# A change to a kernel

A Trainium2 kernel in raw Bass. Each change is traced through the code before it is run; then its result is given, and at the end why.

## The inputs

From the reference program:

~~~python
kernel_name = 'mk_cond_resid_d1_seqx_r8_565f58'
_drawn_inputs = setup_inputs
def setup_inputs(seed: int=0):
    np.random.seed(seed)
    _w = jnp.asarray
    def _rec_inputs():
        import jax
        import jax.numpy as jnp
        _rk = jax.random.key(seed)
        x = -0.0003929 + 0.9999 * jax.random.normal(jax.random.fold_in(_rk, 1), (32, 128, 128), jnp.float32)
        _lenS = 128 - jax.random.randint(jax.random.fold_in(_rk, 7), (32,), 0, max(1, 128 // 4) + 1, jnp.int32)
        _lenS2 = 128 - jax.random.randint(jax.random.fold_in(_rk, 8), (32,), 0, max(1, 128 // 4) + 1, jnp.int32)
        itok_B_0_7 = jax.random.randint(jax.random.fold_in(_rk, 11), (32,), 0, 8, jnp.int32)
        return (x, itok_B_0_7)
    x, itok_B_0_7 = _rec_inputs()
    def _L0_cond_setup():
        import jax, jax.numpy as jnp
        import numpy as np
        B, S, D, F = (32, 64, 128, 512)
        R_COMMON, R_DOMAIN, E = (16, 16, 8)
        ALPHA = 2.0
        def _expert_lora(x, expert_ids, Wa, Wb):
            Ab = Wa[expert_ids]
            Bb = Wb[expert_ids]
            low = jnp.einsum('bsd,brd->bsr', x, Ab)
            return ALPHA * jnp.einsum('bsr,bor->bso', low, Bb)
        key = jax.random.key(seed)
        ks = jax.random.split(key, 12)
        sd = lambda k, shape: jax.random.normal(k, shape, dtype=jnp.float32) * (1.0 / np.sqrt(shape[-1]))
        return {'hidden_states': jax.random.normal(ks[0], (B, S, D), dtype=jnp.float32), 'expert_ids': jax.random.randint(ks[1], (B,), 0, E, dtype=jnp.int32), 'wi': sd(ks[2], (F, D)), 'wo': sd(ks[3], (D, F)), 'common_wi_a': sd(ks[4], (R_COMMON, D)), 'common_wi_b': sd(ks[5], (F, R_COMMON)), 'common_wo_a': sd(ks[6], (R_COMMON, F)), 'common_wo_b': sd(ks[7], (D, R_COMMON)), 'experts_wi_a': sd(ks[8], (E, R_DOMAIN, D)), 'experts_wi_b': sd(ks[9], (F, R_DOMAIN)) * jnp.ones((E, 1, 1)) * 0.0 + sd(ks[9], (E, F, R_DOMAIN)), 'experts_wo_a': sd(ks[10], (E, R_DOMAIN, F)), 'experts_wo_b': sd(ks[11], (E, D, R_DOMAIN))}
    _L0_cond_all = _L0_cond_setup()
    _L0_cond_in = {k: v for k, v in _L0_cond_all.items() if k in ('wi', 'wo', 'common_wi_a', 'common_wi_b', 'common_wo_a', 'common_wo_b', 'experts_wi_a', 'experts_wi_b', 'experts_wo_a', 'experts_wo_b')}
    del _L0_cond_all
    return {'x': x, 'itok_B_0_7': itok_B_0_7, 'L0_cond_wi': _L0_cond_in['wi'], 'L0_cond_wo': _L0_cond_in['wo'], 'L0_cond_common_wi_a': _L0_cond_in['common_wi_a'], 'L0_cond_common_wi_b': _L0_cond_in['common_wi_b'], 'L0_cond_common_wo_a': _L0_cond_in['common_wo_a'], 'L0_cond_common_wo_b': _L0_cond_in['common_wo_b'], 'L0_cond_experts_wi_a': _L0_cond_in['experts_wi_a'], 'L0_cond_experts_wi_b': _L0_cond_in['experts_wi_b'], 'L0_cond_experts_wo_a': _L0_cond_in['experts_wo_a'], 'L0_cond_experts_wo_b': _L0_cond_in['experts_wo_b']}
def setup_inputs(seed=0):
    import zlib
    import numpy as np
    out = dict(_drawn_inputs(seed))
    spreads = {}
    factors = {}
    for name, (base, spread) in spreads.items():
        noise = np.random.default_rng([zlib.crc32(name.encode()), seed]).standard_normal(out[name].shape)
        drawn = base * np.exp(spread * noise) if base else spread * noise
        out[name] = jnp.asarray(drawn.astype(out[name].dtype))
    for name, factor in factors.items():
        out[name] = (out[name] * factor).astype(out[name].dtype)
    return out
~~~

## The kernel

This version passes the check below. Lines that stand in the diff are not repeated here, as marked.

~~~python
import concourse.bass as bass
# ... lines 2 to 19 stand in the diff
    ctx = ExitStack()
    with ctx:
        def sb(name, shape, dt):
            return ctx.enter_context(nc.sbuf_tensor(name, shape, dt))
        def bank(name):
            return ctx.enter_context(nc.psum_tensor(name, [128, 512], F32))
# ... lines 26 to 380 stand in the diff
    import numpy as np
    import concourse.bacc as bacc
    from concourse.bass_utils import run_bass_kernel_spmd
# ... lines 384 to 406 stand in the diff
    }
# ... lines 408 to 414 stand in the diff
~~~

## The check

Each version is built for the chip and then run in the instruction-level simulator with its race detector on. The run must end, and the outputs must be finite and agree with the reference within bounds. A version can fail by a data race, a semaphore race, a deadlock, NaN or inf, wrong values, a read of memory that it has not written, or a refusal by the build. The simulator fills memory that was never written with NaN and refuses most reads of bytes that still belong to an earlier tile. The race detector takes semaphore waits and drains, with what follows from them, as order. Queue order serves between TensorE's matmuls and transposes, except in the row-tile case below; on another engine it does not order a compute instruction's write after an earlier compute instruction's read, whatever the distance. It also counts as data races, when nothing orders them, two engines on one PSUM bank and 32-partition quadrant, reads included; two matmuls from different row tiles of one tiling mode into one bank and quadrant; and two Pool instructions in which different Q7 cores both read or both write the same 16 partitions, the cores being counted from each operand's start partition. A wait on an engine's compute instruction covers its earlier compute instructions. Most reads of SBUF or PSUM bytes last written under another tensor's name are refused, padding included.

## Change 1, to the kernel above

~~~diff
--- before.py
+++ after.py
@@ -2,18 +2,17 @@
 import concourse.mybir as mybir
 B, S, D, F, R, E = 32, 128, 128, 512, 16, 8
 ALPHA = 2.0
-ROWS = 4
-GROUPS = B // ROWS
-PAIRS = ROWS // 2
-TOK = ROWS * S
 CH = F // 128
-BLK = 4 * R
+HALF = E // 2
+STACK = (HALF + 1) * R
+UP_AHEAD = 8
+UP_BANKS = 4
+OUT_PAIRS = B // 2
 EPAIRS = E // 2
 FOLD = 3 * 2 * R
 FOLDS = 2 * CH
-P_WI, P_EA, P_MASK, P_END = 0, F, F + E * R, F + E * R + 4
-C_IA, C_IB, C_OA, C_OB, C_END = 0, D, D + F, D + 2 * F, 2 * D + 2 * F
-def build(nc, x_t, x, ids, packed, common, ei_b, eo_a, eo_b, wo_t, out):
+WARM_UP = 6
+def build(nc, x_t, x, ids, wi_t, up_factors, co, eo_a, eo_b, wo_t, out):
     F32, F32R, I32 = mybir.dt.float32, mybir.dt.float32r, mybir.dt.int32
     ALU, ACT = mybir.AluOpType, mybir.ActivationFunctionType
     from contextlib import ExitStack
@@ -26,355 +25,209 @@
         def sem(name):
             return ctx.enter_context(nc.semaphore(name))
         ids_sb = sb("ids_sb", [1, B], I32)
-        xt_sb = sb("xt_sb", [128, GROUPS, TOK], F32)
-        x_sb = sb("x_sb", [128, 2, GROUPS // 2, ROWS, D], F32)
-        packed_sb = sb("packed_sb", [128, P_END], F32)
-        common_sb = sb("common_sb", [R, C_END], F32)
+        xt_sb = sb("xt_sb", [128, B, S], F32)
+        x_sb = sb("x_sb", [128, B, D], F32)
+        wi_sb = sb("wi_sb", [128, F], F32)
+        up_b = sb("up_b", [STACK, 2, F], F32)
+        up_a = sb("up_a", [STACK, 2, HALF, D], F32)
+        co_sb = sb("co_sb", [R, F + D], F32)
         eo_a_sb = sb("eo_a_sb", [FOLD, EPAIRS, F], F32)
         eo_b_sb = sb("eo_b_sb", [FOLD, EPAIRS, 2, D], F32)
         wo_sb = sb("wo_sb", [128, CH, D], F32)
-        ei_b_raw = sb("ei_b_raw", [128, 2, PAIRS, F], F32)
-        w1 = sb("w1", [128, F], F32)
-        w1_hi = sb("w1_hi", [128, F], F32R)
-        w1_lo = sb("w1_lo", [128, F], F32R)
+        w1 = sb("w1", [128, E, F], F32)
+        w2 = sb("w2", [128, E, CH, D], F32)
         wo_common = sb("wo_common", [128, CH, D], F32)
-        eo_a_hi = sb("eo_a_hi", [FOLD, EPAIRS, F], F32R)
-        eo_b_hi = sb("eo_b_hi", [FOLD, EPAIRS, 2, D], F32R)
         fold_a = sb("fold_a", [FOLD, EPAIRS, F], F32R)
         fold_b = sb("fold_b", [FOLD, EPAIRS, 2, D], F32R)
-        w2 = sb("w2", [128, E, CH, D], F32)
-        ea_blocks = sb("ea_blocks", [128, E, 2, R, 4], F32R)
-        pair_a = sb("pair_a", [128, 2, PAIRS, 2, 2 * BLK], F32R)
-        ei_b_hi = sb("ei_b_hi", [128, PAIRS, F], F32R)
-        pair_b = sb("pair_b", [128, 2, PAIRS, F], F32R)
-        x_hi = sb("x_hi", [128, 2, TOK], F32R)
-        x_lo = sb("x_lo", [128, 2, TOK], F32R)
-        low_hi = sb("low_hi", [128, TOK], F32R)
-        low_blocks = sb("low_blocks", [128, 2, PAIRS, 2, S], F32R)
-        hidden = sb("hidden", [128, 2, CH, TOK], F32)
-        out_sb = sb("out_sb", [128, 2, ROWS, D], F32)
-        up_ps = [bank(f"up_ps{c}") for c in range(CH)]
-        low_ps = bank("low_ps")
+        zeros = sb("zeros", [128, 512], F32R)
+        hidden = sb("hidden", [128, UP_AHEAD, CH, S], F32)
+        out_sb = sb("out_sb", [128, 2, 2, D], F32)
+        up_ps = [bank(f"up_ps{k}") for k in range(UP_BANKS)]
         down_ps = [bank(f"down_ps{p}") for p in range(2)]
-        fold_ps = bank("fold_ps")
-        w2_ps = [down_ps[1], fold_ps, down_ps[0]]
-        ids_in, common_in, packed_in = sem("ids_in"), sem("common_in"), sem("packed_in")
-        x0_in, x1_in, xt_in = sem("x0_in"), sem("x1_in"), sem("xt_in")
-        eo_in, wo_in = sem("eo_in"), sem("wo_in")
-        ei_b_in = [[sem(f"ei_b_in{p}{q}") for q in range(PAIRS)] for p in range(2)]
-        w1_product, wo_product, w2_product = sem("w1_product"), sem("wo_product"), sem("w2_product")
-        low_product = sem("low_product")
+        w2_ps = [bank(f"w2_ps{k}") for k in range(2)]
+        ids_in, wi_in, co_in, wo_in = sem("ids_in"), sem("wi_in"), sem("co_in"), sem("wo_in")
+        up_b_in = [sem(f"up_b_in{h}") for h in range(2)]
+        up_a_in = [sem(f"up_a_in{h}") for h in range(2)]
+        eo_a_in, eo_b_in = sem("eo_a_in"), sem("eo_b_in")
+        xt_first_in, xt_rest_in, x_in = sem("xt_first_in"), sem("xt_rest_in"), sem("x_in")
+        w1_product = sem("w1_product")
+        wo_product = sem("wo_product")
+        w2_product = sem("w2_product")
         up_product = sem("up_product")
         down_product = sem("down_product")
-        w1_hi_made, ea_hi_made, eo_hi_made = sem("w1_hi_made"), sem("ea_hi_made"), sem("eo_hi_made")
-        x_hi_made = sem("x_hi_made")
-        ei_b_hi_made = sem("ei_b_hi_made")
-        low_hi_made = sem("low_hi_made")
+        fold_a_rounded, fold_b_rounded = sem("fold_a_rounded"), sem("fold_b_rounded")
         hidden_made = sem("hidden_made")
-        w1_made, w1_lo_made, ea_made = sem("w1_made"), sem("w1_lo_made"), sem("ea_made")
-        wo_common_made, fold_made, w2_made = sem("wo_common_made"), sem("fold_made"), sem("w2_made")
-        x_lo_made = sem("x_lo_made")
-        pair_a_made = sem("pair_a_made")
-        pair_b_made = sem("pair_b_made")
-        low_made = sem("low_made")
+        w1_made = sem("w1_made")
+        wo_common_made = sem("wo_common_made")
+        w2_made = sem("w2_made")
         out_made = sem("out_made")
-        zeroed = sem("zeroed")
-        out_slot = [sem(f"out_slot{p}") for p in range(2)]
-        ea = packed_sb[:, P_EA:P_MASK].rearrange("p (e r) -> p e r", e=E)
-        def minus_one_on(k, rows=slice(0, 128)):
-            return packed_sb[rows, P_MASK + k:P_MASK + k + 1]
-        P1_LOW, B_LOW, FOLD_A_LOW, FOLD_B_LOW = range(4)
+        zeroed, fold_a_made, fold_b_made = sem("zeroed"), sem("fold_a_made"), sem("fold_b_made")
+        stored = [sem(f"stored{p}") for p in range(2)]
         block = ctx.enter_context(nc.Block())
         @block.sync
         def _(sp):
-            sp.dma_start(ids_sb[:, :], ids).then_inc(ids_in, 16)
-            sp.dma_start(common_sb[:, :], common).then_inc(common_in, 16)
-            def gather_ei_b(g, p):
-                for r in range(ROWS):
-                    q = r // 2
-                    e = sp.value_load(ids_sb[0:1, bass.ds(g * ROWS + r, 1)], min_val=0, max_val=E - 1)
-                    src = bass.AP(ei_b.tensor, e * (R * F), [[F, R], [0, 4], [1, F]])
-                    at = BLK * (r % 2)
-                    sp.dma_start(ei_b_raw[at:at + BLK, p, q, :], src).then_inc(ei_b_in[p][q], 16)
-            def store(g, p):
-                sp.wait_ge(out_made, g + 1)
-                sp.dma_start(out[:, bass.ds(g, 1), :, :].rearrange("t g r d -> t (g r) d"),
-                             out_sb[:, p, :, :]).then_inc(out_slot[p], 16)
-            sp.wait_ge(ids_in, 16)
-            gather_ei_b(0, 0)
-            gather_ei_b(1, 1)
+            for h in range(2):
+                sp.dma_start(up_b[:, h, :], up_factors[h, :, 0:F]).then_inc(up_b_in[h], 16)
+                sp.dma_start(up_a[:, h, :, :].rearrange("p e d -> p (e d)"),
+                             up_factors[h, :, F:F + HALF * D]).then_inc(up_a_in[h], 16)
+            sp.dma_start(eo_b_sb[:, :, :, :].rearrange("p a e d -> p (a e d)"),
+                         bass.AP(eo_b.tensor, 0, [[0, 3], [EPAIRS * 2 * D, 2 * R], [1, EPAIRS * 2 * D]]))\
+                .then_inc(eo_b_in, 16)
+            sp.dma_start(eo_a_sb[:, :, :].rearrange("p a f -> p (a f)"),
+                         bass.AP(eo_a.tensor, 0, [[0, 3], [EPAIRS * F, 2 * R], [1, EPAIRS * F]]))\
+                .then_inc(eo_a_in, 16)
+            sp.dma_start(xt_sb[:, 0:UP_AHEAD // 2, :], x_t[:, 0:UP_AHEAD // 2, :]).then_inc(xt_first_in, 16)
+            sp.dma_start(wo_sb[:, :, :], wo_t).then_inc(wo_in, 16)
+            sp.dma_start(xt_sb[:, UP_AHEAD // 2:B, :], x_t[:, UP_AHEAD // 2:B, :]).then_inc(xt_rest_in, 16)
+            sp.dma_start(x_sb[:, :, :], x).then_inc(x_in, 16)
+            with sp.Fori(0, OUT_PAIRS // 2) as i:
+                for p in range(2):
+                    n = i * 2 + p
+                    sp.wait_ge(out_made, n + 1)
+                    sp.dma_start(out[:, bass.ds(n, 1), :, :].rearrange("t n r d -> t (n r) d"),
+                                 out_sb[:, p, :, :]).then_inc(stored[p], 16)
             for p in range(2):
-                sp.dma_start(x_sb[:, p, :, :, :], x[:, p, :, :, :]).then_inc(out_slot[p], 16)
-            sp.wait_ge(pair_b_made, PAIRS)
-            gather_ei_b(2, 0)
-            with sp.Fori(0, (GROUPS - 4) // 2) as i:
-                for k in range(2):
-                    g = i * 2 + (k + 3)
-                    sp.wait_ge(pair_b_made, g * PAIRS - PAIRS)
-                    gather_ei_b(g, 1 - k)
-                    store(g - 3, k)
-            sp.wait_ge(pair_b_made, (GROUPS - 2) * PAIRS)
-            gather_ei_b(GROUPS - 1, 1)
-            for g in range(GROUPS - 4, GROUPS):
-                store(g, g % 2)
-            for p in range(2):
-                sp.wait_ge(out_slot[p], 16 + 16 * (GROUPS // 2))
+                sp.wait_ge(stored[p], 16 * (OUT_PAIRS // 2))
         @block.gpsimd
         def _(pool):
-            for raw, src, n in ((eo_a_sb[:, :, :].rearrange("p a f -> p (a f)"), eo_a, EPAIRS * F),
-                                (eo_b_sb[:, :, :, :].rearrange("p a e d -> p (a e d)"), eo_b, EPAIRS * 2 * D)):
-                pool.dma_start(raw, bass.AP(src.tensor, 0, [[n, 2 * R], [0, 3], [1, n]])).then_inc(eo_in, 16)
-            pool.dma_start(wo_sb[:, :, :], wo_t).then_inc(wo_in, 16)
-            pool.memset(ea_blocks[:, :, 1, :, 0:3].bitcast(F32), 0.0).then_inc(zeroed, 1)
-            pool.memset(low_blocks[:, :, :, :, :].bitcast(F32), 0.0).then_inc(zeroed, 1)
-            def gather_ea(g, p):
-                for r in range(ROWS):
-                    e = pool.value_load(ids_sb[0:1, bass.ds(g * ROWS + r, 1)], min_val=0, max_val=E - 1)
-                    pool.tensor_copy(pair_a[:, p, r // 2, :, BLK * (r % 2):BLK * (r % 2) + BLK],
-                                     ea_blocks[:, bass.ds(e, 1), :, :, :].rearrange("p e w r b -> p (e w) (r b)"))\
-                        .then_inc(pair_a_made, 1)
-            pool.wait_ge(ids_in, 16)
-            pool.wait_ge(zeroed, 2)
-            pool.wait_ge(ea_hi_made, 2)
-            pool.wait_ge(ea_made, 1)
-            gather_ea(0, 0)
-            pool.dma_start(xt_sb[:, 2:GROUPS, :], x_t[:, 2:GROUPS, :]).then_inc(xt_in, 16)
-            gather_ea(1, 1)
-            with pool.Fori(0, (GROUPS - 2) // 2) as i:
-                for k in range(2):
-                    g = i * 2 + (k + 2)
-                    pool.wait_ge(low_product, g - 1)
-                    gather_ea(g, k)
+            pool.memset(zeros[:, :].bitcast(F32), 0.0).then_inc(zeroed, 1)
+            low = slice(2 * 2 * R, 3 * 2 * R)
+            pool.wait_ge(fold_b_rounded, 1)
+            pool.tensor_tensor(fold_b[low, :, :, :].rearrange("p a e d -> p (a e d)"),
+                               eo_b_sb[low, :, :, :].rearrange("p a e d -> p (a e d)"),
+                               fold_b[low, :, :, :].rearrange("p a e d -> p (a e d)"), ALU.subtract)\
+                .then_inc(fold_b_made, 1)
+            low = slice(2 * R, 2 * 2 * R)
+            for h in range(2):
+                cols = slice(h * F // 2, (h + 1) * F // 2)
+                pool.wait_ge(fold_a_rounded, h + 1)
+                pool.tensor_tensor(fold_a[low, :, cols], eo_a_sb[low, :, cols], fold_a[low, :, cols], ALU.subtract)\
+                    .then_inc(fold_a_made, 1)
         @block.scalar
         def _(act):
-            act.dma_start(packed_sb[:, :], packed).then_inc(packed_in, 16)
-            act.dma_start(xt_sb[:, 0, :], x_t[:, 0, :]).then_inc(x0_in, 16)
-            act.dma_start(xt_sb[:, 1, :], x_t[:, 1, :]).then_inc(x1_in, 16)
-            def split_x(g, p, loaded):
-                if loaded is xt_in:
-                    act.wait_ge(up_product, g * CH - CH)
-                act.wait_ge(loaded, 16)
-                act.activation(x_hi[:, p, :], xt_sb[:, bass.ds(g, 1), :].rearrange("p g t -> p (g t)"),
-                               ACT.Copy).then_inc(x_hi_made, 1)
-            def split_ei_b(g, p, nth, first=False):
-                for q in range(PAIRS):
-                    if not first:
-                        act.wait_ge(pair_b_made, g * PAIRS - PAIRS + q + 1)
-                    act.wait_ge(ei_b_in[p][q], nth * 32)
-                    act.activation(ei_b_hi[:, q, :], ei_b_raw[:, p, q, :], ACT.Copy).then_inc(ei_b_hi_made, 1)
-            def split_low(g, first=False):
-                if not first:
-                    act.wait_ge(low_made, g * 2)
-                act.wait_ge(low_product, g + 1)
-                act.activation(low_hi[:, :], low_ps[:, :], ACT.Copy).then_inc(low_hi_made, 1)
-            def relu(g, p, c):
-                act.wait_ge(up_product, g * CH + c + 1)
-                act.activation(hidden[:, p, c, :], up_ps[c][:, :], ACT.Relu).then_inc(hidden_made, 1)
-            def group(g, p, nth=None, loaded=None, prepare=True):
-                if prepare:
-                    split_x(g + 1, 1 - p, loaded)
-                relu(g, p, 0)
-                relu(g, p, 1)
-                if prepare:
-                    split_ei_b(g + 1, 1 - p, nth)
-                    split_low(g + 1)
-                relu(g, p, 2)
-                relu(g, p, 3)
-            split_x(0, 0, x0_in)
-            act.wait_ge(packed_in, 16)
-            act.activation(ea_blocks[:, :, 0, :, 0:3],
-                           ea.rearrange("p e (r o) -> p e r o", o=1).to_broadcast([128, E, R, 3]),
-                           ACT.Copy, scale=ALPHA).then_inc(ea_hi_made, 1)
-            act.activation(ea_blocks[:, :, 1, :, 3], ea, ACT.Copy, scale=ALPHA).then_inc(ea_hi_made, 1)
-            act.wait_ge(w1_made, 1)
-            act.activation(w1_hi[:, :], w1[:, :], ACT.Copy).then_inc(w1_hi_made, 1)
-            act.wait_ge(eo_in, 32)
-            act.activation(eo_a_hi[:, :, :], eo_a_sb[:, :, :], ACT.Copy).then_inc(eo_hi_made, 1)
-            act.activation(eo_b_hi[:, :, :, :], eo_b_sb[:, :, :, :], ACT.Copy).then_inc(eo_hi_made, 1)
-            split_ei_b(0, 0, 1, first=True)
-            split_low(0, first=True)
-            group(0, 0, 1, x1_in)
-            with act.Fori(0, (GROUPS - 2) // 2) as i:
-                group(i * 2 + 1, 1, i + 2, xt_in)
-                group(i * 2 + 2, 0, i + 2, xt_in)
-            group(GROUPS - 1, 1, prepare=False)
+            act.dma_start(wi_sb[:, :], wi_t).then_inc(wi_in, 16)
+            act.dma_start(ids_sb[:, :], ids).then_inc(ids_in, 16)
+            act.dma_start(co_sb[:, :], co).then_inc(co_in, 16)
+            act.wait_ge(eo_b_in, 16)
+            act.activation(fold_b[:, :, :, :].rearrange("p a e d -> p (a e d)"),
+                           eo_b_sb[:, :, :, :].rearrange("p a e d -> p (a e d)"), ACT.Copy).then_inc(fold_b_rounded, 1)
+            act.wait_ge(eo_a_in, 16)
+            for h in range(2):
+                cols = slice(h * F // 2, (h + 1) * F // 2)
+                act.activation(fold_a[:, :, cols], eo_a_sb[:, :, cols], ACT.Copy).then_inc(fold_a_rounded, 1)
+            with act.Fori(0, B // UP_AHEAD) as i:
+                for k in range(UP_AHEAD):
+                    act.wait_ge(up_product, i * UP_AHEAD + (k + 1))
+                    act.activation(hidden[:, k, :, :].rearrange("p c t -> p (c t)"), up_ps[k % UP_BANKS][:, :],
+                                   ACT.Relu).then_inc(hidden_made, 1)
         @block.vector
         def _(dve):
-            def low_part_x(g, p):
-                dve.wait_ge(x_hi_made, g + 1)
-                dve.tensor_tensor(x_lo[:, p, :], xt_sb[:, bass.ds(g, 1), :].rearrange("p g t -> p (g t)"),
-                                  x_hi[:, p, :], ALU.subtract).then_inc(x_lo_made, 1)
-            def blocks_b(g, p):
-                for q in range(PAIRS):
-                    dve.wait_ge(ei_b_hi_made, g * PAIRS + q + 1)
-                    dve.scalar_tensor_tensor(out=pair_b[:, p, q, :], in0=ei_b_hi[:, q, :], scalar=minus_one_on(B_LOW),
-                                             in1=ei_b_raw[:, p, q, :], op0=ALU.mult, op1=ALU.add)\
-                        .then_inc(pair_b_made, 1)
-            def blocks_low(g, p):
-                dve.wait_ge(low_hi_made, g + 1)
-                for h in range(2):
-                    at = slice(BLK * h, BLK * h + BLK)
-                    dve.scalar_tensor_tensor(
-                        out=low_blocks[at, p, :, h, :],
-                        in0=low_hi[at, :].rearrange("p (q h t) -> p q h t", q=PAIRS, h=2)[:, :, h, :],
-                        scalar=minus_one_on(P1_LOW, at),
-                        in1=low_ps[at, :].rearrange("p (q h t) -> p q h t", q=PAIRS, h=2)[:, :, h, :],
-                        op0=ALU.mult, op1=ALU.add).then_inc(low_made, 1)
-            def finish(i, p):
-                g = i * 2 + p
-                dve.wait_ge(out_slot[p], i * 16 + 16)
-                dve.wait_ge(down_product, g + 1)
-                dve.tensor_tensor(out_sb[:, p, :, :].rearrange("p r d -> p (r d)"), down_ps[p][:, :],
-                                  x_sb[:, p, bass.ds(i, 1), :, :].rearrange("p i r d -> p (i r d)"), ALU.add)\
-                    .then_inc(out_made, 1)
-            def add_w2(n):
-                c, e = n // 2, n % 2 * 4
-                dve.wait_ge(w2_product, n + 1)
-                dve.scalar_tensor_tensor(
-                    out=w2[:, e:e + 4, c, :], in0=w2_ps[n % 3][:, :].rearrange("p (e d) -> p e d", e=4), scalar=ALPHA,
-                    in1=wo_common[:, c, :].rearrange("p (o d) -> p o d", o=1).to_broadcast([128, 4, D]),
-                    op0=ALU.mult, op1=ALU.add).then_inc(w2_made, 1)
-            def group(g, p, i):
-                low_part_x(g + 1, 1 - p)
-                blocks_b(g + 1, 1 - p)
-                blocks_low(g + 1, 1 - p)
-                finish(i, 1 - p)
-            dve.wait_ge(packed_in, 16)
-            dve.wait_ge(w1_product, 1)
-            dve.scalar_tensor_tensor(out=w1[:, :], in0=fold_ps[:, :], scalar=ALPHA, in1=packed_sb[:, P_WI:P_EA],
-                                     op0=ALU.mult, op1=ALU.add).then_inc(w1_made, 1)
-            low_part_x(0, 0)
-            dve.wait_ge(ea_hi_made, 1)
-            dve.scalar_tensor_tensor(out=ea_blocks[:, :, 0, :, 3], in0=ea, scalar=ALPHA, in1=ea_blocks[:, :, 0, :, 0],
-                                     op0=ALU.mult, op1=ALU.subtract).then_inc(ea_made, 1)
-            dve.wait_ge(w1_hi_made, 1)
-            dve.tensor_tensor(w1_lo[:, :], w1[:, :], w1_hi[:, :], ALU.subtract).then_inc(w1_lo_made, 1)
-            for n, (made, hi, raw, low_rows) in enumerate(((fold_a[:, :, :], eo_a_hi[:, :, :], eo_a_sb[:, :, :], FOLD_A_LOW),
-                                      (fold_b[:, :, :, :], eo_b_hi[:, :, :, :], eo_b_sb[:, :, :, :], FOLD_B_LOW))):
-                dve.wait_ge(eo_hi_made, n + 1)
-                dve.scalar_tensor_tensor(out=made, in0=hi, scalar=minus_one_on(low_rows, slice(0, FOLD)), in1=raw,
-                                         op0=ALU.mult, op1=ALU.add).then_inc(fold_made, 1)
-            blocks_b(0, 0)
-            dve.wait_ge(zeroed, 2)
-            blocks_low(0, 0)
+            def finish(n, p, reused=True):
+                if reused:
+                    dve.wait_ge(stored[p], (n - p) * 8)
+                dve.wait_ge(down_product, n + 1)
+                dve.tensor_tensor(out_sb[:, p, :, :], down_ps[p][:, 0:2 * D].rearrange("p (r d) -> p r d", r=2),
+                                  x_sb[:, bass.ds(n * 2, 2), :], ALU.add).then_inc(out_made, 1)
+            dve.wait_ge(wi_in, 16)
+            for e in range(E):
+                dve.wait_ge(w1_product, e + 1)
+                dve.scalar_tensor_tensor(out=w1[:, e, :], in0=up_ps[e % UP_BANKS][:, :], scalar=ALPHA, in1=wi_sb[:, :],
+                                         op0=ALU.mult, op1=ALU.add).then_inc(w1_made, 1)
             dve.wait_ge(wo_in, 16)
             dve.wait_ge(wo_product, 1)
             dve.scalar_tensor_tensor(out=wo_common[:, :, :].rearrange("p c d -> p (c d)"), in0=down_ps[0][:, :],
                                      scalar=ALPHA, in1=wo_sb[:, :, :].rearrange("p c d -> p (c d)"),
                                      op0=ALU.mult, op1=ALU.add).then_inc(wo_common_made, 1)
             dve.wait_ge(wo_common_made, 1)
-            for n in range(3):
-                add_w2(n)
-            low_part_x(1, 1)
-            blocks_b(1, 1)
-            blocks_low(1, 1)
-            for n in range(3, FOLDS):
-                add_w2(n)
-            with dve.Fori(0, (GROUPS - 2) // 2) as i:
-                group(i * 2 + 1, 1, i)
-                group(i * 2 + 2, 0, i)
-            finish(GROUPS // 2 - 1, 0)
-            finish(GROUPS // 2 - 1, 1)
+            for n in range(FOLDS):
+                c, e = n // 2, n % 2 * 4
+                dve.wait_ge(w2_product, n + 1)
+                dve.scalar_tensor_tensor(
+                    out=w2[:, e:e + 4, c, :], in0=w2_ps[n % 2][:, :].rearrange("p (e d) -> p e d", e=4), scalar=ALPHA,
+                    in1=wo_common[:, c, :].rearrange("p (o d) -> p o d", o=1).to_broadcast([128, 4, D]),
+                    op0=ALU.mult, op1=ALU.add).then_inc(w2_made, 1)
+            dve.wait_ge(x_in, 16)
+            for n in range(2):
+                finish(n, n, reused=False)
+            with dve.Fori(1, OUT_PAIRS // 2) as i:
+                for p in range(2):
+                    finish(i * 2 + p, p)
         @block.tensor
         def _(pe):
+            def expert(j):
+                return pe.value_load(ids_sb[0:1, bass.ds(j, 1)], min_val=0, max_val=E - 1)
+            def up(j, k, e, first=False):
+                if not first:
+                    pe.wait_ge(hidden_made, j - UP_BANKS + 1)
+                for c in range(CH):
+                    last = pe.matmul(up_ps[k][:, c * S:(c + 1) * S],
+                                     w1[:, bass.ds(e, 1), c * 128:(c + 1) * 128].rearrange("p e f -> p (e f)"),
+                                     xt_sb[:, bass.ds(j, 1), :].rearrange("p j t -> p (j t)"), start=True, stop=True)
+                last.then_inc(up_product, 1)
+            def down(j, k, e, reused=True):
+                p = k // 2 % 2
+                if reused and k % 2 == 0:
+                    pe.wait_ge(out_made, (j - k) // 2 + (k // 2 - 1))
+                pe.wait_ge(hidden_made, j + 1)
+                for c in range(CH):
+                    last = pe.matmul(down_ps[p][:, k % 2 * D:(k % 2 + 1) * D], hidden[:, k, c, :],
+                                     w2[:, bass.ds(e, 1), c, :].rearrange("p e d -> p (e d)"),
+                                     start=(c == 0), stop=(c == CH - 1))
+                if k % 2 == 1:
+                    last.then_inc(down_product, 1)
             def fold_w2(n):
                 if n == 0:
-                    pe.wait_ge(fold_made, 2)
-                elif n == 1:
-                    pe.wait_ge(w1_made, 1)
-                elif n == 2:
-                    pe.wait_ge(wo_common_made, 1)
-                else:
-                    pe.wait_ge(w2_made, n - 2)
+                    pe.wait_ge(fold_b_made, 1)
+                if n % (FOLDS // 2) == 0:
+                    pe.wait_ge(fold_a_made, n // (FOLDS // 2) + 1)
+                if n >= 2:
+                    pe.wait_ge(w2_made, n - 1)
                 for k in range(2):
                     c, pair = n // 2, n % 2 * 2 + k
-                    last = pe.matmul(w2_ps[n % 3][:, k * 2 * D:(k + 1) * 2 * D], fold_a[:, pair, c * 128:(c + 1) * 128],
+                    last = pe.matmul(w2_ps[n % 2][:, k * 2 * D:(k + 1) * 2 * D], fold_a[:, pair, c * 128:(c + 1) * 128],
                                      fold_b[:, pair, :, :].rearrange("p e d -> p (e d)"), start=True, stop=True)
                 last.then_inc(w2_product, 1)
-            def low(g, p, first=False):
-                if not first:
-                    pe.wait_ge(low_made, g * 2)
-                pe.wait_ge(pair_a_made, (g + 1) * ROWS)
-                pe.wait_ge(x_lo_made, g + 1)
-                for q in range(PAIRS):
-                    cols = slice(q * 2 * S, (q + 1) * 2 * S)
-                    pe.matmul(low_ps[:, cols], pair_a[:, p, q, 0, :], x_hi[:, p, cols], start=True, stop=False)
-                    last = pe.matmul(low_ps[:, cols], pair_a[:, p, q, 1, :], x_lo[:, p, cols], start=False, stop=True)
-                last.then_inc(low_product, 1)
-            def up_shared(g, p, c, first=False):
-                if not first:
-                    pe.wait_ge(hidden_made, g * CH - CH + c + 1)
-                cw = slice(c * 128, (c + 1) * 128)
-                pe.matmul(up_ps[c][:, :], w1_hi[:, cw], x_hi[:, p, :], start=True, stop=False)
-                if first and c == 0:
-                    pe.wait_ge(x_lo_made, 1)
-                pe.matmul(up_ps[c][:, :], w1_hi[:, cw], x_lo[:, p, :], start=False, stop=False)
-                if first and c == 0:
-                    pe.wait_ge(w1_lo_made, 1)
-                pe.matmul(up_ps[c][:, :], w1_lo[:, cw], x_hi[:, p, :], start=False, stop=False)
-            def up_expert(g, p, c):
-                if c == 0:
-                    pe.wait_ge(low_made, g * 2 + 2)
-                    pe.wait_ge(pair_b_made, (g + 1) * PAIRS)
-                for q in range(PAIRS):
-                    last = pe.matmul(up_ps[c][:, q * 2 * S:(q + 1) * 2 * S], pair_b[:, p, q, c * 128:(c + 1) * 128],
-                                     low_blocks[:, p, q, :, :].rearrange("p h t -> p (h t)"),
-                                     start=False, stop=(q == PAIRS - 1))
-                last.then_inc(up_product, 1)
-            def down(g, p, r):
-                e = pe.value_load(ids_sb[0:1, bass.ds(g * ROWS + r, 1)], min_val=0, max_val=E - 1)
-                if r == 0:
-                    pe.wait_ge(hidden_made, (g + 1) * CH)
-                for c in range(CH):
-                    last = pe.matmul(down_ps[p][:, r * D:(r + 1) * D], hidden[:, p, c, r * S:(r + 1) * S],
-                                     w2[:, bass.ds(e, 1), c, :].rearrange("p e d -> p (e d)"),
-                                     start=(c == 0), stop=(c == CH - 1))
-                if r == ROWS - 1:
-                    last.then_inc(down_product, 1)
-            def group(g, p, prepare=True):
-                for c in range(CH):
-                    up_shared(g, p, c)
-                    up_expert(g, p, c)
-                if prepare:
-                    low(g + 1, 1 - p)
-                for r in range(ROWS):
-                    down(g - 1, 1 - p, r)
-            pe.wait_ge(common_in, 16)
-            pe.matmul(fold_ps[:, :], common_sb[:, C_IA:C_IB], common_sb[:, C_IB:C_OA], start=True, stop=True)\
-                .then_inc(w1_product, 1)
+            pe.wait_ge(zeroed, 1)
+            for n in range(WARM_UP):
+                pe.matmul(down_ps[0][:, :], zeros[:, 0:128], zeros[:, :], start=True, stop=True)
+            for e in range(E):
+                h = e // HALF
+                if e % HALF == 0:
+                    pe.wait_ge(up_b_in[h], 16)
+                    pe.wait_ge(up_a_in[h], 16)
+                if e >= UP_BANKS:
+                    pe.wait_ge(w1_made, e - UP_BANKS + 1)
+                pe.matmul(up_ps[e % UP_BANKS][:, :], up_a[:, h, e % HALF, :], up_b[:, h, :], start=True, stop=True)\
+                    .then_inc(w1_product, 1)
+            pe.wait_ge(co_in, 16)
             for c in range(CH):
-                last = pe.matmul(down_ps[0][:, c * D:(c + 1) * D], common_sb[:, C_OA + c * 128:C_OA + (c + 1) * 128],
-                                 common_sb[:, C_OB:C_END], start=True, stop=True)
+                last = pe.matmul(down_ps[0][:, c * D:(c + 1) * D], co_sb[:, c * 128:(c + 1) * 128],
+                                 co_sb[:, F:F + D], start=True, stop=True)
             last.then_inc(wo_product, 1)
-            pe.wait_ge(w1_hi_made, 1)
-            pe.wait_ge(x_hi_made, 1)
-            for c in range(CH):
-                up_shared(0, 0, c, first=True)
-            low(0, 0, first=True)
-            for n in range(3):
-                fold_w2(n)
-            for c in range(CH):
-                up_expert(0, 0, c)
-            low(1, 1)
-            folds = [(3, 4), (5, 6), (7,), ()]
-            for c in range(CH):
-                up_shared(1, 1, c)
-                up_expert(1, 1, c)
-                for n in folds[c]:
-                    fold_w2(n)
-            low(2, 0)
             pe.wait_ge(ids_in, 16)
+            pe.wait_ge(w1_made, E)
+            experts = [expert(j) for j in range(UP_AHEAD)]
+            pe.wait_ge(xt_first_in, 16)
+            for j in range(UP_AHEAD):
+                if j == UP_AHEAD // 2:
+                    pe.wait_ge(xt_rest_in, 16)
+                up(j, j % UP_BANKS, experts[j], first=(j < UP_BANKS))
+                if j >= UP_AHEAD // 2:
+                    for n in range((j - UP_AHEAD // 2) * 2, (j - UP_AHEAD // 2) * 2 + 2):
+                        fold_w2(n)
             pe.wait_ge(w2_made, FOLDS)
-            for r in range(ROWS):
-                down(0, 0, r)
-            with pe.Fori(0, (GROUPS - 4) // 2) as i:
-                group(i * 2 + 2, 0)
-                group(i * 2 + 3, 1)
-            group(GROUPS - 2, 0)
-            group(GROUPS - 1, 1, prepare=False)
-            pe.wait_ge(out_made, GROUPS - 2)
-            for r in range(ROWS):
-                down(GROUPS - 1, 1, r)
+            pe.wait_ge(wo_common_made, 1)
+            for j in range(UP_AHEAD - 1):
+                down(j, j, experts[j], reused=(j >= 4))
+            with pe.Fori(1, B // UP_AHEAD) as i:
+                before = expert(i * UP_AHEAD - 1)
+                for k in range(UP_AHEAD):
+                    j = i * UP_AHEAD + k
+                    e = expert(j)
+                    up(j, k % UP_BANKS, e)
+                    down(j - 1, (k - 1) % UP_AHEAD, before)
+                    before = e
+            down(B - 1, UP_AHEAD - 1, expert(B - 1))
 def kernel(x, itok_B_0_7, L0_cond_wi, L0_cond_wo, L0_cond_common_wi_a, L0_cond_common_wi_b,
            L0_cond_common_wo_a, L0_cond_common_wo_b, L0_cond_experts_wi_a, L0_cond_experts_wi_b,
            L0_cond_experts_wo_a, L0_cond_experts_wo_b):
@@ -384,23 +237,28 @@
     def lay(a):
         return np.ascontiguousarray(a)
     x = np.asarray(x)
-    row = np.arange(128)
-    masks = np.stack([np.where(row % n == k, -1.0, 0.0) for n, k in ((4, 1), (4, 2), (3, 1), (3, 2))], 1)
-    masks = masks.astype(np.float32)
-    ei_a = np.asarray(L0_cond_experts_wi_a).reshape(E * R, D)
+    ei_a = np.asarray(L0_cond_experts_wi_a)
+    up_factors = np.zeros((2, STACK, F + HALF * D), np.float32)
+    for h in range(2):
+        up_factors[h, :HALF * R, :F] = np.asarray(L0_cond_experts_wi_b)[h * HALF:(h + 1) * HALF]\
+            .transpose(0, 2, 1).reshape(HALF * R, F)
+        up_factors[h, HALF * R:, :F] = np.asarray(L0_cond_common_wi_b).T
+        for k in range(HALF):
+            cols = slice(F + k * D, F + (k + 1) * D)
+            up_factors[h, k * R:(k + 1) * R, cols] = ei_a[h * HALF + k]
+            up_factors[h, HALF * R:, cols] = np.asarray(L0_cond_common_wi_a)
     eo_a = np.asarray(L0_cond_experts_wo_a).reshape(EPAIRS, 2, R, F).transpose(1, 2, 0, 3)
     by_pair = np.asarray(L0_cond_experts_wo_b).reshape(EPAIRS, 2, D, R)
     eo_b = np.zeros((2, R, EPAIRS, 2, D), np.float32)
     for k in range(2):
         eo_b[k, :, :, k, :] = by_pair[:, k].transpose(2, 0, 1)
     arrays = {
-        "x_t": lay(x.reshape(B * S, D).T).reshape(D, GROUPS, TOK),
-        "x": lay(x.reshape(GROUPS // 2, 2, ROWS, S, D).transpose(3, 1, 0, 2, 4)),
+        "x_t": lay(x.transpose(2, 0, 1)),
+        "x": lay(x.transpose(1, 0, 2)),
         "ids": lay(np.asarray(itok_B_0_7).reshape(1, B)),
-        "packed": lay(np.concatenate([np.asarray(L0_cond_wi).T, ei_a.T, masks], 1)),
-        "common": lay(np.concatenate([np.asarray(L0_cond_common_wi_a), np.asarray(L0_cond_common_wi_b).T,
-                                      np.asarray(L0_cond_common_wo_a), np.asarray(L0_cond_common_wo_b).T], 1)),
-        "ei_b": lay(np.asarray(L0_cond_experts_wi_b).transpose(0, 2, 1)),
+        "wi_t": lay(np.asarray(L0_cond_wi).T),
+        "up_factors": up_factors,
+        "co": lay(np.concatenate([np.asarray(L0_cond_common_wo_a), np.asarray(L0_cond_common_wo_b).T], 1)),
         "eo_a": lay(eo_a.reshape(2 * R, EPAIRS, F)),
         "eo_b": eo_b.reshape(2 * R, EPAIRS, 2, D),
         "wo_t": lay(np.asarray(L0_cond_wo).T.reshape(CH, 128, D).transpose(1, 0, 2)),
@@ -408,7 +266,7 @@
     nc = bacc.Bacc("TRN2", target_bir_lowering=False, num_devices=1)
     args = [nc.dram_tensor(n, a.shape, mybir.dt.from_np(a.dtype), kind="ExternalInput").ap()
             for n, a in arrays.items()]
-    args.append(nc.dram_tensor("out", (S, GROUPS, ROWS, D), mybir.dt.float32, kind="ExternalOutput").ap())
+    args.append(nc.dram_tensor("out", (S, OUT_PAIRS, 2, D), mybir.dt.float32, kind="ExternalOutput").ap())
     build(nc, *args)
     result = run_bass_kernel_spmd(nc, [arrays], core_ids=[0])
     return lay(result.results[0]["out"].reshape(S, B, D).transpose(1, 0, 2))
~~~

### Trace

1. Hunks in order.
 - Constants: groups of four rows give way to single rows. HALF=4, STACK=80, UP_AHEAD=8, UP_BANKS=4, OUT_PAIRS=16, FOLD=96, WARM_UP=6.
 - Buffers: new `up_b`, `up_a`, `zeros`, `co_sb`, `wi_sb`; reshaped `w1`, `hidden`, `xt_sb`, `x_sb`, `out_sb`. Banks: `up_ps` x4, `down_ps` x2, `w2_ps` x2.
 - Semaphores: one per load, plus `fold_*_rounded`, `fold_*_made`, `stored`.
 - Sync: loads and stores. Pool: one memset and three subtractions. Scalar: rounding and Relu. Vector: `w1`, `wo_common`, `w2`, outputs. Tensor: warm-up, `w1`, common, up, folds, down.
 - Host: new layouts and an output of (S,16,2,D).

2. Space. The large tiles are 16 KiB each: `xt_sb`, `x_sb`, `w1`, `w2`, `hidden`, 80 KiB together. The rest are `eo_a_sb`, `fold_a` (8 each), `up_b`, `up_a`, `eo_b_sb`, `fold_b` (4 each) and small ones, roughly 47 KiB. About 127 KiB is far under the limit. The banks come to 4+2+2=8, exactly PSUM.

3. Does the `w1` product use the right rows? `up_factors[h]` holds 64 expert rows and 16 common rows. Columns after F place expert k's A in its own 16 rows and common A in the last 16; everything else is host zero. K=80, output [128 d, 512 f], then `ALPHA * ps + wi`. Both DMAs fill all 80 rows, and PE waits for both semaphores per half. For e=4, `w1_made >= 1` covers the read of bank 0; for e=7, 4 covers bank 3. The values are right.

4. Is `down_ps[0]` safe early? Six warm-ups write it, then four common matmuls of K=16, all on PE from row 0, in issue order. DVE reads after `wo_product`, and `down` starts after `wo_common_made >= 1`. `zeros` is written before the warm-up by `zeroed`. This ordering holds.

5. Fold operands. The source `[[0, 3], [n, 32], [1, n]]` puts three copies at rows 0–31, 32–63, 64–95. Scalar rounds all 96 rows. Pool then turns `fold_b[64:96]` and `fold_a[32:64]` into residuals. The sum is hi·hi + lo·hi + hi·lo, as wanted. The in-place Pool operand has the same addresses for in1 and output. `fold_a_rounded >= h+1` gates each half; PE waits `fold_a_made` 1 at n=0 (columns 0–255, c=0,1) and 2 at n=4 (c=2,3). Pool's read of `eo_b_sb` follows the DMA through Scalar's wait.

6. `w2_ps[n%2]`: n=2 waits `w2_made >= 1`, n=7 waits 6, the right readers. Expert index `n%2*4` with pair `n%2*2+k` agrees, and the zero blocks of `eo_b` separate the two experts of a pair. DVE reads `wo_common` only after its own semaphore.

7. Up and hidden. Trip j=4 waits `hidden_made >= 1` (bank 0's j=0); j=8 waits 5; j=31 waits 28. Relu at j=8 overwrites `hidden[:, 0]`, last read by `down(0)`, issued before `up(8)`; `up_product >= 9` covers it. At j=31, slot 7 was read by `down(23)`, issued before `up(31)`. No WAR is left open. The four up matmuls use disjoint columns with start and stop both set, so clearing written-bits loses nothing.

8. Down. Pair n uses bank n%2 and two 128-column blocks; the second block's start clears bits only after the first group has finished. For j=4, the wait is `out_made >= 1`; in the loop at j=8 it is 3, since `(8-0)//2 + (0-1)` = 3, pairs 0..2. Bank 0 last held pair 2, so 3 suffices. For k=0 in the loop, `down(i*8-1, 7)` is odd and needs no bank wait. `down(31)` closes pair 15.

9. Outputs. `finish(n, p)` for n>=2 waits `stored[p] >= 16*i`, with i earlier stores per slot. The store waits `out_made n+1`; only one store per slot semaphore is in flight. The end value is 128, as waited. The layout (S,16,2,D) reshaped to (S,B,D) and transposed is correct.

10. Deadlock? PE in the prologue needs folds, which need Scalar's rounding, which precedes its Relu loop and depends on loads alone. DVE reaches folds after `w1` and `wo_common`, whose matmuls come earlier on PE. DVE then needs `x_in`, which Sync issues before its store loop. No cycle.

11. Now the Pool queue itself. `pool.memset(zeros[:, :].bitcast(F32), 0.0)` starts at partition 0 and spans 128: counted from that start, core 4 writes partitions 64–79, core 5 writes 80–95, core 2 writes 32–47, core 3 writes 48–63. The first subtraction has `low = slice(2 * 2 * R, 3 * 2 * R)`, 64–95: counted from start 64, core 0 writes 64–79 and core 1 writes 80–95. Are the two ordered? Between them stands only `pool.wait_ge(fold_b_rounded, 1)`, raised by Scalar, which waits only on `eo_b_in`. Neither depends on the memset. `zeroed` is waited on by PE alone.

12. Does queue order serve? The Trainium skill's GPSIMD page states that consecutive Pool instructions are not a barrier between the Q7 cores; each begins the next as it finishes its share. The bytes of `zeros` and `fold_b` differ, so ordinary overlap is absent. The check, however, counts different cores both writing the same 16 partitions, and counts two reads as well, which no byte conflict could explain. By that wording memset and the first subtraction clash on 64–95.

13. The second kind of subtraction, on 32–63 with cores 0 and 1, clashes with the memset too. The `fold_a` waits come from Scalar, whose chain is eo loads only; no path returns to `zeroed`. Between the subtractions themselves the partitions differ (64–95 against 32–63), or the cores agree, so nothing arises there.

14. Weighing. Values, waits, banks and space hold. The one exposed place is Pool's 128-partition memset beside subtractions at partitions 64 and 32 with no wait on `zeroed`; the remaining doubt is whether distinct byte ranges exempt it. The forecast is a data race reported on Pool, ahead of any wrong value.

Verdict before the run: it fails with a data race (chance of passing: 42 in 100).

### Result

The version was refused by the build.

~~~text
AssertionError: a register-held lhsT / LDWEIGHTS address is not supported with float32 operands
  line 270, in kernel: build(nc, *args)
  line 155, in build: @block.tensor
  line 214, in _: up(j, j % UP_BANKS, experts[j], first=(j < UP_BANKS))
  line 163, in up: last = pe.matmul(up_ps[k][:, c * S:(c + 1) * S],
~~~

## Trying a fix

The build refuses a float32 matmul whose lhsT address is held in a register. In `up`, lhsT is `w1[:, bass.ds(e, 1), ...]`; `w1` is F32 and `e` comes from `expert(j)`, a `value_load`. Change 1 set this off: the earlier kernel kept lhsT static. `down` loads `w2` through a register too, but as the moving operand; `hidden` stays static. Swapping operands in `up` would put tokens on the partitions, which `down` cannot use. A repair can stage the chosen matrix at a static address. Pool, idle after the folds, can copy it into four slots; each copy waits for the slot's previous `up`. The copies span all cores, so they must follow the subtractions. Steps 11 to 13 already name the Pool clash with the memset, closed here by a wait on `zeroed`.

~~~diff
--- before.py
+++ after.py
@@ -36,4 +36,5 @@
         wo_sb = sb("wo_sb", [128, CH, D], F32)
         w1 = sb("w1", [128, E, F], F32)
+        w1_row = sb("w1_row", [128, UP_BANKS, F], F32)
         w2 = sb("w2", [128, E, CH, D], F32)
         wo_common = sb("wo_common", [128, CH, D], F32)
@@ -59,4 +60,5 @@
         hidden_made = sem("hidden_made")
         w1_made = sem("w1_made")
+        w1_row_made = sem("w1_row_made")
         wo_common_made = sem("wo_common_made")
         w2_made = sem("w2_made")
@@ -93,4 +95,5 @@
             pool.memset(zeros[:, :].bitcast(F32), 0.0).then_inc(zeroed, 1)
             low = slice(2 * 2 * R, 3 * 2 * R)
+            pool.wait_ge(zeroed, 1)
             pool.wait_ge(fold_b_rounded, 1)
             pool.tensor_tensor(fold_b[low, :, :, :].rearrange("p a e d -> p (a e d)"),
@@ -104,4 +107,18 @@
                 pool.tensor_tensor(fold_a[low, :, cols], eo_a_sb[low, :, cols], fold_a[low, :, cols], ALU.subtract)\
                     .then_inc(fold_a_made, 1)
+            def gather_w1(j, k):
+                e = pool.value_load(ids_sb[0:1, bass.ds(j, 1)], min_val=0, max_val=E - 1)
+                pool.tensor_copy(w1_row[:, k, :], w1[:, bass.ds(e, 1), :].rearrange("p e f -> p (e f)"))\
+                    .then_inc(w1_row_made, 1)
+            pool.wait_ge(fold_a_made, 2)
+            pool.wait_ge(ids_in, 16)
+            pool.wait_ge(w1_made, E)
+            for k in range(UP_BANKS):
+                gather_w1(k, k)
+            with pool.Fori(1, B // UP_BANKS) as i:
+                for k in range(UP_BANKS):
+                    j = i * UP_BANKS + k
+                    pool.wait_ge(up_product, j - UP_BANKS + 1)
+                    gather_w1(j, k)
         @block.scalar
         def _(act):
@@ -160,7 +177,8 @@
                 if not first:
                     pe.wait_ge(hidden_made, j - UP_BANKS + 1)
+                pe.wait_ge(w1_row_made, j + 1)
                 for c in range(CH):
                     last = pe.matmul(up_ps[k][:, c * S:(c + 1) * S],
-                                     w1[:, bass.ds(e, 1), c * 128:(c + 1) * 128].rearrange("p e f -> p (e f)"),
+                                     w1_row[:, k, c * 128:(c + 1) * 128],
                                      xt_sb[:, bass.ds(j, 1), :].rearrange("p j t -> p (j t)"), start=True, stop=True)
                 last.then_inc(up_product, 1)
~~~

Every lhsT address is now static. `up(j)` waits for copy j; copy j waits for `up(j - 4)`, so at j=4 the wait is 1 and at j=31 it is 28. The folds on Pool need no `up`, so no cycle forms. `w1_row` adds 8 KiB per partition, about 135 in all. The waits on `zeroed` and `fold_a_made` order different Pool cores. What remains is a later refusal, such as an index expression in `down`; passing is more likely. Chance of passing: 77 in 100.

The patched version ran through, but was refused by a rule of the check.

~~~text
negative_wait: it waits on a semaphore against a negative constant, or a register that may be negative, for which a chip waits for ever: leave such a wait out: ['PE_tmp_896']
loaded_wait: it waits on a semaphore against a value that is loaded from memory and that nothing bounds; a chip waits for ever on a negative one: load it with value_load(min_val=, max_val=), which asserts them, or wait against max(value, 0): ['PE_tmp_896']
~~~

### A second try, on top of the first

The first fault is gone: the patched version builds and runs through. What shows now is a rule on waits that the refusal had hidden. `PE_tmp_896` is a register on the tensor engine whose sign the check cannot bound. The likely source is the `out_made` wait in `down`, the only printed wait with a division: `(j - k) // 2 + (k // 2 - 1)`. In the loop `down` receives `j - 1`, which is `i * 8 + k - 1`; for its slot 0 the quotient, `i * 4`, then loses 1. The true value is 3 or more, since `i` starts at 1, but a divided register can hide that. The purely affine waits, such as the one on `hidden_made`, are not distinguished by this division. A repair can give the same counts from the trip number without dividing a register.

~~~diff
--- before.py
+++ after.py
@@ -183,8 +183,8 @@
                                      xt_sb[:, bass.ds(j, 1), :].rearrange("p j t -> p (j t)"), start=True, stop=True)
                 last.then_inc(up_product, 1)
-            def down(j, k, e, reused=True):
+            def down(j, k, e, trip=0, reused=True):
                 p = k // 2 % 2
                 if reused and k % 2 == 0:
-                    pe.wait_ge(out_made, (j - k) // 2 + (k // 2 - 1))
+                    pe.wait_ge(out_made, trip * (UP_AHEAD // 2) + k // 2 - 1)
                 pe.wait_ge(hidden_made, j + 1)
                 for c in range(CH):
@@ -244,5 +244,5 @@
                     e = expert(j)
                     up(j, k % UP_BANKS, e)
-                    down(j - 1, (k - 1) % UP_AHEAD, before)
+                    down(j - 1, (k - 1) % UP_AHEAD, before, i)
                     before = e
             down(B - 1, UP_AHEAD - 1, expert(B - 1))
~~~

The counts stay the same: 1 and 2 in the prologue for j=4 and j=6; in trip i, `i * 4` plus -1, 0, 1 or 2, hence 3 at the least. The last `down` has the odd slot 7 and does not wait on `out_made`. The expression is now affine in a loop counter that starts at 1, like waits that drew no complaint. The risk is that the named register belongs to another wait. Chance of passing: 83 in 100.

The patched version passed the check.

The pass confirms the static `lhsT` and, with the affine count, the end of both complaints; it was not run on a chip. The refusal is cured by the first patch. The last edit leaves every count as it was, none of them negative, so it only quiets the check. `up(0)` now waits for Pool's subtractions. The wait on `zeroed` was not tested alone. "each copy waits": the first four do not. "the only printed wait with a division": `n // (FOLDS // 2) + 1` and `16 * (OUT_PAIRS // 2)` divide too, but only Python integers. "about 135" is nearer 133.

## Why change 1 failed

The rule that decides the case comes from the message: a float32 matmul takes no runtime index in its stationary operand. The earlier kernel met it with Python indices there, choosing the expert beforehand in `gather_ea` and `gather_ei_b`.

The second rule comes from the check: a wait's count has to be provably not negative. The earlier kernel's counts were sums and products of loop counters, with no register divided.

On a chip. The build refuses this version, so no program exists and nothing reaches a chip.

The trace in hindsight. Step 7 handled `up` through its waits and its written-bits, but did not ask which matmul argument `bass.ds(e, 1)` lands in. Step 3 followed `w1` only through its making. Step 14's "the one exposed place" is false: the `lhsT` in `up` was exposed too, and it decided the result. The printed sign was the contrast: in the old kernel `bass.ds(e, 1)` stood, among matmul operands, only in moving `w2`.

Step 8 counted the `out_made` wait correctly, 3 at j=8, but did not ask whether the form `(j - k) // 2` leaves the check a bound. Step 14's statement that the waits hold is true of their counts, not of that form.

Steps 11 to 14 forecast a Pool race between the `zeros` memset and the subtractions. The build stopped first, so that race was not run. The reasoning stands: no wait on `zeroed` separated them, and the check's rule goes by partitions and cores, so step 14's doubt about distinct byte ranges does not exempt them. The patched version adds `pool.wait_ge(zeroed, 1)`.

Step 2's total is slightly high: the smaller tiles come to about 44.6 KiB, not 47, which changes nothing.

To carry over. When a change moves a runtime index into a matmul, check which argument carries it and its dtype: a register-held `lhsT` in float32 is refused, while the moving operand `w2[:, bass.ds(e, 1), c, :]` builds. Where a wait's count divides a register, see that the check can still bound its sign: write the same count without the division, or wait against `max(value, 0)`, as the message offers.
